# A change to a kernel

A Trainium2 kernel in raw Bass. Each change is traced through the code before it is run; then its result is given, and at the end why.

## The inputs

From the reference program:

~~~python
kernel_name = 'mk_macaron_d1_jaxref_r8_10ed35'
~~~

The reference program's inputs, by name, type and shape:

~~~text
L0_attn_x: float32 [8, 512, 128]
L0_attn_ln_w: float32 [128]
L0_attn_ln_b: float32 [128]
L0_attn_tmk: float32 [128]
L0_attn_tmv: float32 [128]
L0_attn_tmr: float32 [128]
L0_attn_decay_w: float32 [128]
L0_attn_Wk: float32 [128, 128]
L0_attn_Wv: float32 [128, 128]
L0_attn_Wr: float32 [128, 128]
L0_attn_Wo: float32 [128, 128]
L0_ffn_wf: float32 [128, 128]
L0_ffn_uf: float32 [128, 128]
L0_ffn_bf: float32 [128]
L0_ffn_wi: float32 [128, 128]
L0_ffn_ui: float32 [128, 128]
L0_ffn_bi: float32 [128]
L0_ffn_wc: float32 [128, 128]
L0_ffn_uc: float32 [128, 128]
L0_ffn_bc: float32 [128]
L0_ffn_wo: float32 [128, 128]
L0_ffn_uo: float32 [128, 128]
L0_ffn_bo: float32 [128]
L0_ffn_in_c: float32 [128]
~~~

## The kernel

This version passes the check below. Lines that stand in the diff are not repeated here, as marked.

~~~python
from contextlib import ExitStack
import concourse.bass as bass
from concourse import mybir
F32 = mybir.dt.float32
F32R = mybir.dt.float32r
ALU = mybir.AluOpType
ACT = mybir.ActivationFunctionType
P = 128
T = 8
N = 512
NT = N // P
# ... lines 12 to 20 stand in the diff
            return ctx.enter_context(nc.sbuf_tensor(name, shape, dt))
# ... lines 22 to 35 stand in the diff
        minus_half = sb("minus_half", [P, NT])
        bn = sb("bn", [P, 3, 2, NT, 6])
        mv = sb("mv", [P, 3, 2, NT, 2])
        sc = sb("sc", [P, 3, 2, 8, NT])
        y_rows = sb("y_rows", [P, 2, NT, P])
        x_hi, x_lo = sb("x_hi", [P, T, N], F32R), sb("x_lo", [P, T, N], F32R)
# ... lines 42 to 48 stand in the diff
        a = sb("a", [P, N])
        a_hi, a_lo = sb("a_hi", [P, 2, N + 2], F32R), sb("a_lo", [P, 2, N + 2], F32R)
        k_sb, kv, s_sb = sb("k_sb", [P, N]), sb("kv", [P, N]), sb("s_sb", [P, N])
# ... lines 52 to 61 stand in the diff
                S[name] = sem(name)
            return S[name]
        V = {n: v_cols[:, i:i + 1] for i, n in enumerate(VECTORS)}
        gate_bias = [V["bi"], V["bc"], V["bf"]]
        gate_fn = [ACT.Sigmoid, ACT.Tanh, ACT.Sigmoid]
        def wait(eng, name, value):
            if isinstance(value, int) and value <= 0:
                return
            eng.wait_ge(s(name), value)
        def run_slots(eng, slot, first, loop_from, loop_to, last):
            for i in range(first, loop_from):
                slot(i, i % 2)
            if loop_to > loop_from:
                assert (loop_to - loop_from) % 2 == 0 and loop_from % 2 == 0
                if LOOPS:
                    with eng.Fori(loop_from, loop_to - 1, 2) as i:
                        slot(i, 0)
                        slot(i + 1, 1)
                else:
                    for i in range(loop_from, loop_to):
                        slot(i, i % 2)
            for i in range(loop_to, last):
                slot(i, i % 2)
        def flat(tile):
            return tile.rearrange("p n d -> p (n d)")
        block = ctx.enter_context(nc.Block())
        def load_weights(eng, group):
            eng.dma_start(w_t[:, 4 * group:4 * group + 4], weights[:, 4 * group:4 * group + 4]).then_inc(s(f"w{group}_loaded"), 16)
        @block.sync
        def _(sp):
            sp.dma_start(X[:, 0], x[0]).then_inc(s("x0_loaded"), 16)
            load_weights(sp, 0)
            sp.dma_start(X[:, 1], x[1]).then_inc(s("x1_loaded"), 16)
# ... lines 95 to 112 stand in the diff
                                        scale=sc[:, ln, par, scale_at, n:n + 1], bias=sc[:, ln, par, bias_at, n:n + 1])
                i.then_inc(s(done), 1)
            act.wait_ge(s("v_loaded"), 16)
            sc_e.activation(decay[:], V["decay_w"], ACT.Sigmoid).then_inc(s("decay_ready"), 1)
            act.wait_ge(s("w1_loaded"), 16)
            sc_e.activation(flat(wc_hi[:]), flat(w_t[:, 4:8]), ACT.Copy).then_inc(s("wc_hi"), 1)
            def y0(t, par):
                if isinstance(t, int) and t >= T:
                    return
                wait(act, "sc0", t + 1)
                wait(act, "t0", t - 1)
                normalise(y_rows[:, par], X[:, t], 0, par, 1, 3, "y0")
            def hi0(t, par):
                if isinstance(t, int) and t >= T:
                    return
                wait(act, "t0", t + 1)
                sc_e.activation(x_hi[:, t], ps_t[:], ACT.Copy).then_inc(s("x0_hi"), 1)
            y0(0, 0)
            hi0(0, 0)
            y0(1, 1)
            def slot0(t, par):
                for hf in range(2):
                    cols = slice(hf * HALF, (hf + 1) * HALF)
                    for g in range(GATES):
                        wait(act, f"gate1_mm{hf}", GATES * t + g + 1)
# ... lines 138 to 153 stand in the diff
                normalise(z_rows[:, par], x1[:, par], 1, par, 1, 3, "z1")
            def a1(t, par):
# ... lines 156 to 181 stand in the diff
                    wait(act, "kv", t)
                    sc_e.activation(k_sb[:], ps_k[:], ACT.Copy).then_inc(s("k"), 1)
                if before:
                    wait(act, "sc2", tp + 1)
                    wait(act, "t2", tp - 1)
                    normalise(y_rows[:, qpar], X[:, tp], 2, qpar, 1, 3, "y2")
                if now:
# ... lines 189 to 196 stand in the diff
                    sc_e.activation(x_hi[:, qpar], ps_t[:], ACT.Copy).then_inc(s("x2_hi"), 1)
                if nxt:
                    z1(t + 1, qpar)
                    a1(t + 1, qpar)
                if before:
                    for g in range(GATES):
                        wait(act, "gate2_mm", GATES * tp + g + 1)
# ... lines 204 to 223 stand in the diff
            def chain(ops, own, t, done_at):
                for n, op in enumerate(ops):
                    i = op()
                    if n + 1 in done_at:
                        i.then_inc(s(done_at[n + 1]), 1)
                        if n + 1 < len(ops):
                            wait(pool, done_at[n + 1], t + 1)
                    else:
                        i.then_inc(s(own), 1)
                        wait(pool, own, (len(ops) - len(done_at)) * t + n + 1 - sum(d <= n for d in done_at))
            def scalars(ln, t, par, own, done, used):
                mean, var = mv[:, ln, par, :, 0], mv[:, ln, par, :, 1]
                q = [sc[:, ln, par, i] for i in range(8)]
                wait(pool, used, t - 1)
                by, plus = (1.0 + EPS, EPS * EPS) if ln == 1 else (1.0, EPS)
                ops = [
                    lambda: g_e.tensor_scalar(q[0], var, by, plus, ALU.mult, ALU.add),
                    lambda: g_e.tensor_tensor(q[1], q[0], minus_half[:], ALU.pow),
                    lambda: g_e.tensor_scalar(q[2], mean, -1.0, 0.0, ALU.mult, ALU.add),
                    lambda: g_e.tensor_tensor(q[3], q[2], q[1], ALU.mult),
                ]
                if ln == 1:
                    ops += [
                        lambda: g_e.tensor_scalar(q[4], var, 1.0, EPS, ALU.mult, ALU.add),
                        lambda: g_e.tensor_tensor(q[7], q[4], minus_half[:], ALU.pow),
                        lambda: g_e.tensor_tensor(q[6], q[2], q[7], ALU.mult),
                        lambda: g_e.tensor_scalar(q[5], q[7], 1.0, 1.0, ALU.mult, ALU.add),
                    ]
                chain(ops, own, t, {4: done, 8: "sc1b"} if ln == 1 else {4: done})
            def sc0(t, par):
                if isinstance(t, int) and t >= T:
# ... lines 255 to 261 stand in the diff
                    j = t - 1
                    for prev in range(2):
                        i = g_e.tensor_scalar(mix[:, 2 * j + prev], w_t[:, 8 + j], tm_cols[:, 2 * j + prev:2 * j + prev + 1],
                                              0.0, ALU.mult, ALU.add)
                    if j == 2:
                        i.then_inc(s("mix_ready"), 1)
                if t == 5:
                    g_e.tensor_scalar(flat(mix_hi[:]), flat(mix[:]), 1.0, 0.0, ALU.mult, ALU.add).then_inc(s("mix_hi"), 1)
                if t == 6:
                    pool.wait_ge(s("mix_hi"), 1)
                    g_e.tensor_tensor(flat(mix_lo[:]), flat(mix[:]), flat(mix_hi[:]).bitcast(F32), ALU.subtract).then_inc(s("mix_lo"), 1)
            pool.wait_ge(s("w2_loaded"), 16)
            pool.wait_ge(s("tm_ready"), 1)
            def slot0(t, par):
                if t == 5:
                    pool.wait_ge(s("mix_ready"), 1)
                for hf in range(2):
                    cols = slice(hf * HALF, (hf + 1) * HALF)
                    wait(pool, f"gate1_{hf}", GATES * t + 2)
# ... lines 281 to 292 stand in the diff
                for n in range(NT):
# ... lines 294 to 312 stand in the diff
                    scalars(2, tp, qpar, "own2", "sc2", "y2")
                if nxt:
# ... lines 315 to 331 stand in the diff
            def stats(src, ln, t, par, own, done, used):
                wait(dve, used, t - 1)
                for n in range(NT):
                    i = v_e.bn_stats(bn[:, ln, par, n], src[:, n])
                i.then_inc(s(own), 1)
                wait(dve, own, t + 1)
# ... lines 338 to 343 stand in the diff
                stats(X[:, t], 0, t, par, "bn0", "mv0", "sc0")
            def lo0(t, par):
                if isinstance(t, int) and t >= T:
                    return
                wait(dve, "x0_hi", t + 1)
                v_e.tensor_tensor(x_lo[:, t], ps_t[:], x_hi[:, t].bitcast(F32),
                                  ALU.subtract).then_inc(s("x0_lo"), 1)
            v_e.memset(a_hi[:, :, 0:2].bitcast(F32), 0.0)
            v_e.memset(a_lo[:, :, 0:2].bitcast(F32), 0.0).then_inc(s("pad_ready"), 1)
            dve.wait_ge(s("x0_loaded"), 16)
            stats0(0, 0)
            dve.wait_ge(s("v_loaded"), 16)
            v_e.tensor_copy(c[:], V["in_c"].to_broadcast([P, N])).then_inc(s("c_init"), 1)
            dve.wait_ge(s("c_init"), 1)
            v_e.tensor_copy(c_hi[:], c[:]).then_inc(s("c_init"), 1)
            dve.wait_ge(s("c_init"), 2)
            v_e.tensor_tensor(c_lo[:], c[:], c_hi[:].bitcast(F32), ALU.subtract).then_inc(s("c_init"), 1)
            dve.wait_ge(s("w0_loaded"), 16)
            v_e.tensor_copy(flat(wx_hi[:]), flat(w_t[:, 0:4])).then_inc(s("wx_hi"), 1)
            dve.wait_ge(s("wx_hi"), 1)
            v_e.tensor_tensor(flat(wx_lo[:]), flat(w_t[:, 0:4]), flat(wx_hi[:]).bitcast(F32), ALU.subtract).then_inc(s("wx_ready"), 1)
            dve.wait_ge(s("wc_hi"), 1)
            v_e.tensor_tensor(flat(wc_lo[:]), flat(w_t[:, 4:8]), flat(wc_hi[:]).bitcast(F32), ALU.subtract).then_inc(s("wc_ready"), 1)
            for j, name in enumerate(("tmk", "tmv", "tmr")):
                v_e.tensor_copy(tm_cols[:, 2 * j:2 * j + 1], V[name])
                i = v_e.tensor_scalar(tm_cols[:, 2 * j + 1:2 * j + 2], V[name], -1.0, 1.0, ALU.mult, ALU.add)
            i.then_inc(s("tm_ready"), 1)
            lo0(0, 0)
            dve.wait_ge(s("x1_loaded"), 16)
# ... lines 373 to 401 stand in the diff
                wait(dve, "a", t + 1)
                wait(dve, "r_mm", t - 1)
# ... lines 404 to 419 stand in the diff
                    v_e.tensor_tensor(kv[:], ps_v[:], k_sb[:], ALU.mult).then_inc(s("kv"), 1)
                    wait(dve, "kv", t + 1)
# ... lines 422 to 427 stand in the diff
                    v_e.tensor_tensor(ro[:], ps_o[:], r_sb[:], ALU.mult).then_inc(s("ro"), 1)
                if before:
                    wait(dve, "x2_hi", tp + 1)
                    v_e.tensor_tensor(x_lo[:, qpar], ps_t[:], x_hi[:, qpar].bitcast(F32), ALU.subtract).then_inc(s("x2_lo"), 1)
                if now:
                    wait(dve, "t3", t + 1)
                    wait(dve, "res1", t + 1)
                    v_e.tensor_tensor(flat(X[:, t]), ps_o[:], flat(res[:, par]), ALU.add).then_inc(s("x2"), 1)
                if nxt:
                    split_a(t + 1, qpar)
                if now:
                    wait(dve, "x2", t + 1)
                    stats(X[:, t], 2, t, par, "bn2", "mv2", "sc2")
                if before:
                    wait(dve, "gate2", GATES * (tp + 1))
                    v_e.tensor_tensor(fc[:], gate[:, 2], c[:], ALU.mult).then_inc(s("fc2"), 1)
                    wait(dve, "fc2", tp + 1)
                    wait(dve, "ig2", tp + 1)
                    v_e.tensor_tensor(c[:], fc[:], ig[:], ALU.add).then_inc(s("c2"), 1)
                    wait(dve, "c2", tp + 1)
# ... lines 448 to 474 stand in the diff
            def product3(dst, w_hi, w_lo, r_hi, r_lo, start, stop):
                t_e.matmul(dst, w_hi, r_hi, start=start, stop=False)
                t_e.matmul(dst, w_lo, r_hi, start=False, stop=False)
                return t_e.matmul(dst, w_hi, r_lo, start=False, stop=stop)
            def transpose4(dst, src):
                for n in range(NT):
                    i = t_e.transpose(dst[:, n * P:(n + 1) * P], src[:, n], ident[:])
                return i
            pe.wait_ge(s("ident_ready"), 1)
            def t0(t, par):
                if isinstance(t, int) and t >= T:
                    return
# ... lines 487 to 510 stand in the diff
                    for g in range(GATES):
                        wait(pe, f"gate1_{hf}", GATES * (t - 1) + g + 1 if not isinstance(t, int) or t else 0)
                        dst = ps_half[hf][g][:, :HALF]
                        product3(dst, wx_hi[:, g], wx_lo[:, g], x_hi[:, t, cols], x_lo[:, t, cols], True, False)
# ... lines 515 to 536 stand in the diff
                product3(dst, mix_hi[:, 2 * j], mix_lo[:, 2 * j], a_hi[:, par, row], a_lo[:, par, row], True, False)
                product3(dst, mix_hi[:, 2 * j + 1], mix_lo[:, 2 * j + 1], a_hi[:, par, prev], a_lo[:, par, prev],
                         False, True).then_inc(s(done), 1)
# ... lines 540 to 554 stand in the diff
                    mixed(ps_k[:], 0, par, "k_mm")
                    wait(pe, "kv", t)
                    mixed(ps_v[:], 1, par, "v_mm")
                    wait(pe, "xo2", t - 1)
                    mixed(ps_r[:], 2, par, "r_mm")
                    wait(pe, "scan", t + 1)
                    wait(pe, "x2", t)
# ... lines 562 to 567 stand in the diff
                    for g in range(GATES):
                        wait(pe, "gate2", GATES * (tp - 1) + g + 1 if not isinstance(t, int) or tp else 0)
                        product3(ps_gate[g][:], wc_hi[:, g], wc_lo[:, g], c_hi[:], c_lo[:], True, False)
                if now:
                    wait(pe, "ro", t + 1)
                    transpose4(ps_o, ro.rearrange("p (n d) -> p n d", n=NT)).then_inc(s("t3"), 1)
                if nxt:
                    t1(t + 1, qpar)
                if before:
                    wait(pe, "x2_lo", tp + 1)
# ... lines 578 to 593 stand in the diff
    import numpy as np
    import concourse.bacc as bacc
    from concourse.bass_utils import run_bass_kernel_spmd
    nc = bacc.Bacc("TRN2", target_bir_lowering=False, num_devices=1)
    arrays = {}
    def dram(name, array):
        arrays[name] = np.ascontiguousarray(array)
        return nc.dram_tensor(name, arrays[name].shape, mybir.dt.from_np(arrays[name].dtype), kind="ExternalInput").ap()
    x = dram("x", inputs["L0_attn_x"].reshape(T, NT, P, P).transpose(0, 2, 1, 3))
# ... lines 603 to 608 stand in the diff
~~~

## The check

Each version is built for the chip and then run in the instruction-level simulator with its race detector on. The run must end, and the outputs must be finite and agree with the reference within bounds. A version can fail by a data race, a semaphore race, a deadlock, NaN or inf, wrong values, a read of memory that it has not written, or a refusal by the build. The simulator fills memory that was never written with NaN and refuses most reads of bytes that still belong to an earlier tile.

## Change 1, to the kernel above

~~~diff
--- before.py
+++ after.py
@@ -12,9 +12,9 @@
 HALF = N // 2
 EPS = 1e-5
 WEIGHTS = ["wi", "wc", "wf", "wo", "ui", "uc", "uf", "uo", "Wk", "Wv", "Wr", "Wo"]
-VECTORS = ["bi", "bc", "bf", "in_c", "decay_w", "ln_w", "ln_b", "tmk", "tmv", "tmr"]
+VECTORS = ["bi", "bc", "bf", "bo", "in_c", "decay_w", "ln_w", "ln_b", "tmk", "tmv", "tmr"]
 GATES = 3
-def macaron_kernel(nc, x, out, weights, vectors, bo):
+def macaron_kernel(nc, x, out, weights, vectors):
     ctx = ExitStack()
     with ctx:
         def sb(name, shape, dt=F32):
@@ -22,14 +22,13 @@
         def sem(name):
             return ctx.enter_context(nc.semaphore(name))
         X = sb("X", [P, T, NT, P])
-        XO = sb("XO", [P, T, NT, P])
+        H = sb("H", [P, T, N])
         w_t = sb("w_t", [P, len(WEIGHTS), P])
         wx_hi, wx_lo = sb("wx_hi", [P, 4, P], F32R), sb("wx_lo", [P, 4, P], F32R)
         wc_hi, wc_lo = sb("wc_hi", [P, 4, P], F32R), sb("wc_lo", [P, 4, P], F32R)
         mix = sb("mix", [P, 6, P])
         mix_hi, mix_lo = sb("mix_hi", [P, 6, P], F32R), sb("mix_lo", [P, 6, P], F32R)
         v_cols = sb("v_cols", [P, len(VECTORS)])
-        bo_row, ones_row = sb("bo_row", [1, P]), sb("ones_row", [1, P])
         tm_cols = sb("tm_cols", [P, 6])
         decay = sb("decay", [P, 1])
         ident = sb("ident", [P, P])
@@ -42,7 +41,7 @@
         gate = sb("gate", [P, GATES, N])
         ig, fc, c = sb("ig", [P, N]), sb("fc", [P, N]), sb("c", [P, N])
         c_hi, c_lo = sb("c_hi", [P, N], F32R), sb("c_lo", [P, N], F32R)
-        cuo = sb("cuo", [P, NT, P])
+        cuo = sb("cuo", [P, N])
         x1 = sb("x1", [P, 2, NT, P])
         z_rows = sb("z_rows", [P, 2, NT, P])
         res = sb("res", [P, 2, NT, P])
@@ -52,10 +51,13 @@
         r_sb, ro = sb("r_sb", [P, N]), sb("ro", [P, N])
         bank = [ctx.enter_context(nc.psum_tensor(f"bank{i}", [P, N], F32)) for i in range(8)]
         ps_t = bank[0]
-        ps_xo = bank[1:3]
+        ps_h = bank[1:5]
         ps_half = [bank[2:5], bank[5:8]]
         ps_k, ps_v, ps_r, ps_o = bank[1], bank[2], bank[3], bank[4]
         ps_gate = bank[5:8]
+        ps_last = bank[3], bank[4]
+        ps_out = bank[0], bank[1]
+        LAST = list(range(T - 2, T)) + list(range(T - 2))
         S = {}
         def s(name):
             if name not in S:
@@ -95,18 +97,15 @@
             for t in range(2, T):
                 sp.dma_start(X[:, t], x[t]).then_inc(s("x_loaded"), 16)
             load_weights(sp, 2)
-            def store(t, _):
-                wait(sp, "out_ready", t + 1)
+            for n, t in enumerate(LAST):
+                sp.wait_ge(s("out_ready"), n + 1)
                 sp.dma_start(out[t], X[:, t]).then_inc(s("stored"), 16)
-            for t in range(T):
-                store(t, 0)
             sp.wait_ge(s("stored"), 16 * T)
         @block.scalar
         def _(act):
             sc_e = nc.scalar
             act.dma_start(v_cols[:], vectors).then_inc(s("v_loaded"), 16)
             load_weights(act, 1)
-            act.dma_start(bo_row[:], bo.rearrange("(a n) -> a n", a=1)).then_inc(s("bo_loaded"), 16)
             def normalise(dst, src, ln, par, scale_at, bias_at, done):
                 for n in range(NT):
                     i = sc_e.activation(dst[:, n], src[:, n], ACT.Identity,
@@ -138,16 +137,18 @@
                         wait(act, f"ig1_{hf}" if g < 2 else f"fc1_{hf}", t)
                         sc_e.activation(gate[:, g, cols], ps_half[hf][g][:, :HALF], gate_fn[g],
                                         bias=gate_bias[g]).then_inc(s(f"gate1_{hf}"), 1)
-                    if hf == 0:
-                        hi0(t + 1, 1 - par)
-                y0(t + 2, par)
-            run_slots(act, slot0, 0, 2, T - 2, T)
-            def xo1(t):
-                wait(act, "xo1_mm", t + 1)
-                sc_e.activation(flat(XO[:, t]), ps_xo[t % 2][:], ACT.Copy).then_inc(s("xo1"), 1)
+                    if hf == 0 and isinstance(t, int) and t == 0:
+                        hi0(1, 1)
+                        y0(2, 0)
+                    elif hf == 0:
+                        hi0(t + 2, par)
+                if isinstance(t, int) and t == 0:
+                    hi0(2, 0)
+                y0(t + 3, 1 - par)
+            run_slots(act, slot0, 0, 2, T - 4, T)
             def tanh1(t):
-                wait(act, "hpre1", t)
-                sc_e.activation(flat(XO[:, t]), flat(XO[:, t]), ACT.Tanh).then_inc(s("h1"), 1)
+                wait(act, "h1_mm", t + 1)
+                sc_e.activation(H[:, t], ps_h[t % 4][:], ACT.Tanh, bias=V["bo"]).then_inc(s("h1"), 1)
             def z1(t, par):
                 wait(act, "sc1", t + 1)
                 wait(act, "t1", t - 1)
@@ -156,26 +157,17 @@
                 wait(act, "t1", t + 1)
                 wait(act, "a_lo", t)
                 sc_e.activation(a[:], ps_t[:], ACT.Identity, scale=V["ln_w"], bias=V["ln_b"]).then_inc(s("a"), 1)
-            xo1(0)
-            wait(act, "cuo1_mm", 1)
-            sc_e.activation(flat(cuo[:]), bank[3][:], ACT.Copy).then_inc(s("cuo1"), 1)
-            xo1(1)
-            act.wait_ge(s("hpre1_first"), 1)
-            tanh1(0)
-            xo1(2)
-            xo1(3)
-            tanh1(1)
-            xo1(4)
-            xo1(5)
+            for t in range(5):
+                tanh1(t)
             z1(0, 0)
-            xo1(6)
+            tanh1(5)
             a1(0, 0)
-            xo1(7)
+            tanh1(6)
+            tanh1(7)
             def slot1(t, par):
                 tp, qpar = t - 1, 1 - par
                 now = not (isinstance(t, int) and t >= T)
                 nxt = not (isinstance(t, int) and t + 1 >= T)
-                nxt2 = not (isinstance(t, int) and t + 2 >= T)
                 before = not (isinstance(t, int) and t < 1)
                 if now:
                     wait(act, "k_mm", t + 1)
@@ -189,8 +181,6 @@
                     wait(act, "r_mm", t + 1)
                     wait(act, "ro", t)
                     sc_e.activation(r_sb[:], ps_r[:], ACT.Sigmoid).then_inc(s("r"), 1)
-                if nxt2:
-                    tanh1(t + 2)
                 if before:
                     wait(act, "t2", tp + 1)
                     wait(act, "xo2_mm", tp - 1)
@@ -204,20 +194,23 @@
                         wait(act, "ig2" if g < 2 else "fc2", tp)
                         sc_e.activation(gate[:, g], ps_gate[g][:], gate_fn[g],
                                         bias=gate_bias[g]).then_inc(s("gate2"), 1)
-                    wait(act, "xo2_mm", tp + 1)
-                    sc_e.activation(flat(XO[:, tp]), ps_r[:], ACT.Copy).then_inc(s("xo2"), 1)
+                    if not (isinstance(t, int) and tp >= T - 2):
+                        wait(act, "xo2_mm", tp + 1)
+                        sc_e.activation(H[:, tp], ps_r[:], ACT.Copy).then_inc(s("xo2"), 1)
             run_slots(act, slot1, 0, 2, 6, T + 1)
             wait(act, "cuo2_mm", 1)
-            sc_e.activation(flat(cuo[:]), bank[1][:], ACT.Copy).then_inc(s("cuo2"), 1)
-            for t in range(T):
+            sc_e.activation(cuo[:], bank[5][:], ACT.Copy).then_inc(s("cuo2"), 1)
+            for t in range(T - 2, T):
+                wait(act, "h2_mm", t - T + 3)
+                sc_e.activation(H[:, t], ps_last[t - T + 2][:], ACT.Tanh, bias=V["bo"]).then_inc(s("h2"), 1)
+            for t in range(T - 2):
                 wait(act, f"hpre2_{t % 2}", t // 2 + 1)
-                sc_e.activation(flat(XO[:, t]), flat(XO[:, t]), ACT.Tanh).then_inc(s("h2"), 1)
+                sc_e.activation(H[:, t], H[:, t], ACT.Tanh, bias=V["bo"]).then_inc(s("h2"), 1)
         @block.gpsimd
         def _(pool):
             g_e = nc.gpsimd
             g_e.memset(ident[:], 0.0).then_inc(s("pool_init"), 1)
             g_e.memset(minus_half[:], -0.5).then_inc(s("pool_init"), 1)
-            g_e.memset(ones_row[:], 1.0).then_inc(s("ones_ready"), 1)
             pool.wait_ge(s("pool_init"), 2)
             g_e.affine_select(out=ident[:], in_=ident[:], compare_op=ALU.not_equal, fill=1.0,
                               base=0, pattern=[[-1, P]], channel_multiplier=1).then_inc(s("ident_ready"), 1)
@@ -255,7 +248,7 @@
                     return
                 wait(pool, "mv0", t + 1)
                 scalars(0, t, par, "own0", "sc0", "y0")
-            for t in range(2):
+            for t in range(3):
                 sc0(t, t % 2)
             def mix_part(t):
                 if t in (1, 2, 3):
@@ -281,12 +274,9 @@
                     wait(pool, f"c1_{hf}", t)
                     g_e.tensor_tensor(ig[:, cols], gate[:, 0, cols], gate[:, 1, cols],
                                       ALU.mult).then_inc(s(f"ig1_{hf}"), 1)
-                    if hf == 0:
-                        sc0(t + 2, par)
-                        mix_part(t)
-            run_slots(pool, slot0, 0, 2, T - 2, T)
-            def hpre(t, done):
-                g_e.tensor_tensor(flat(XO[:, t]), flat(XO[:, t]), flat(cuo[:]), ALU.add).then_inc(s(done), 1)
+                sc0(t + 3, 1 - par)
+                mix_part(t)
+            run_slots(pool, slot0, 0, 2, 2, T)
             def res1(t, par):
                 wait(pool, "sc1b", t + 1)
                 wait(pool, "x2", t - 1)
@@ -294,19 +284,12 @@
                     i = g_e.tensor_scalar(res[:, par, n], x1[:, par, n], sc[:, 1, par, 5, n:n + 1],
                                           sc[:, 1, par, 6, n:n + 1], ALU.mult, ALU.add)
                 i.then_inc(s("res1"), 1)
-            wait(pool, "cuo1", 1)
-            wait(pool, "xo1", 2)
-            hpre(1, "hpre1")
             wait(pool, "mv1", 1)
             scalars(1, 0, 0, "own1", "sc1", "z1")
             res1(0, 0)
-            wait(pool, "xo1", 3)
-            hpre(2, "hpre1")
             def slot1(t, par):
                 tp, qpar = t - 1, 1 - par
                 nxt = not (isinstance(t, int) and t + 1 >= T)
-                nxt2 = not (isinstance(t, int) and t + 2 >= T)
-                nxt3 = not (isinstance(t, int) and t + 3 >= T)
                 before = not (isinstance(t, int) and t < 1)
                 if before:
                     wait(pool, "mv2", tp + 1)
@@ -315,17 +298,14 @@
                     wait(pool, "mv1", t + 2)
                     scalars(1, t + 1, qpar, "own1", "sc1", "z1")
                     res1(t + 1, qpar)
-                if nxt3:
-                    wait(pool, "xo1", t + 4)
-                    hpre(t + 3, "hpre1")
                 if before:
                     wait(pool, "gate2", GATES * tp + 2)
                     wait(pool, "c2", tp)
                     g_e.tensor_tensor(ig[:], gate[:, 0], gate[:, 1], ALU.mult).then_inc(s("ig2"), 1)
-            run_slots(pool, slot1, 0, 2, 4, T + 1)
+            run_slots(pool, slot1, 0, 2, 6, T + 1)
             wait(pool, "cuo2", 1)
-            for t in range(0, T, 2):
-                hpre(t, "hpre2_0")
+            for t in (1, 3, 5):
+                g_e.tensor_tensor(H[:, t], H[:, t], cuo[:], ALU.add).then_inc(s("hpre2_1"), 1)
         @block.vector
         def _(dve):
             v_e = nc.vector
@@ -338,6 +318,14 @@
                 for n in range(NT):
                     i = v_e.bn_aggr(mv[:, ln, par, n], bn[:, ln, par, n])
                 i.then_inc(s(done), 1)
+            def bn_part(src, ln, par, n, own):
+                i = v_e.bn_stats(bn[:, ln, par, n], src[:, n])
+                if n == NT - 1:
+                    i.then_inc(s(own), 1)
+            def aggregate_part(ln, par, n, done):
+                i = v_e.bn_aggr(mv[:, ln, par, n], bn[:, ln, par, n])
+                if n == NT - 1:
+                    i.then_inc(s(done), 1)
             def stats0(t, par):
                 if isinstance(t, int) and t >= T:
                     return
@@ -373,29 +361,48 @@
             stats0(1, 1)
             dve.wait_ge(s("x_loaded"), 16 * (T - 2))
             stats0(2, 0)
+            dve.wait_ge(s("sc0"), 2)
+            stats0(3, 1)
             def slot0(t, par):
+                ahead = not (isinstance(t, int) and t + 4 >= T)
                 for hf in range(2):
                     cols = slice(hf * HALF, (hf + 1) * HALF)
+                    def between(n):
+                        if ahead and hf == 0:
+                            bn_part(X[:, t + 4], 0, par, n, "bn0")
+                        elif ahead and n < 2:
+                            aggregate_part(0, par, 2 * n, "mv0")
+                            aggregate_part(0, par, 2 * n + 1, "mv0")
+                    if ahead:
+                        if hf == 0:
+                            wait(dve, "sc0", t + 3)
+                        else:
+                            wait(dve, "bn0", t + 5)
                     wait(dve, f"gate1_{hf}", GATES * (t + 1))
                     v_e.tensor_tensor(fc[:, cols], gate[:, 2, cols], c[:, cols], ALU.mult).then_inc(s(f"fc1_{hf}"), 1)
+                    between(0)
                     wait(dve, f"fc1_{hf}", t + 1)
                     wait(dve, f"ig1_{hf}", t + 1)
                     v_e.tensor_tensor(c[:, cols], fc[:, cols], ig[:, cols], ALU.add).then_inc(s(f"c1_{hf}"), 1)
+                    between(1)
                     wait(dve, f"c1_{hf}", t + 1)
                     v_e.tensor_copy(c_hi[:, cols], c[:, cols]).then_inc(s(f"c1_hi{hf}"), 1)
+                    between(2)
                     wait(dve, f"c1_hi{hf}", t + 1)
                     v_e.tensor_tensor(c_lo[:, cols], c[:, cols], c_hi[:, cols].bitcast(F32),
                                       ALU.subtract).then_inc(s(f"c1_lo{hf}"), 1)
-                    if hf == 0:
-                        lo0(t + 1, 1 - par)
-                stats0(t + 3, 1 - par)
+                    between(3)
+                    if hf == 0 and isinstance(t, int) and t == 0:
+                        lo0(1, 1)
+                lo0(t + 2, par)
             run_slots(dve, slot0, 0, 2, T - 4, T)
             def front1(t, par):
-                wait(dve, "h1", t + 1)
+                wait(dve, "th", t + 1)
                 wait(dve, "res1", t - 1)
                 wait(dve, "z1", t - 1)
-                v_e.scalar_tensor_tensor(out=flat(x1[:, par]), in0=flat(XO[:, t]), scalar=0.5, in1=flat(X[:, t]),
+                v_e.scalar_tensor_tensor(out=flat(x1[:, par]), in0=ps_t[:], scalar=0.5, in1=flat(X[:, t]),
                                          op0=ALU.mult, op1=ALU.add).then_inc(s("x1"), 1)
+            def stats1(t, par):
                 wait(dve, "x1", t + 1)
                 stats(x1[:, par], 1, t, par, "bn1", "mv1", "sc1b")
             def split_a(t, par):
@@ -404,16 +411,16 @@
                 v_e.tensor_copy(a_hi[:, par, 2:], a[:]).then_inc(s("a_hi"), 1)
                 wait(dve, "a_hi", t + 1)
                 v_e.tensor_tensor(a_lo[:, par, 2:], a[:], a_hi[:, par, 2:].bitcast(F32), ALU.subtract).then_inc(s("a_lo"), 1)
-            dve.wait_ge(s("cuo1"), 1)
-            dve.wait_ge(s("xo1"), 1)
-            v_e.tensor_tensor(flat(XO[:, 0]), flat(XO[:, 0]), flat(cuo[:]), ALU.add).then_inc(s("hpre1_first"), 1)
             front1(0, 0)
+            stats1(0, 0)
             def slot1(t, par):
                 tp, qpar = t - 1, 1 - par
                 now = not (isinstance(t, int) and t >= T)
                 nxt = not (isinstance(t, int) and t + 1 >= T)
                 nxt2 = not (isinstance(t, int) and t + 2 >= T)
                 before = not (isinstance(t, int) and t < 1)
+                if nxt2:
+                    front1(t + 2, par)
                 if now:
                     wait(dve, "k", t + 1)
                     wait(dve, "v_mm", t + 1)
@@ -422,6 +429,9 @@
                     wait(dve, "o_mm", t)
                     v_e.tensor_tensor_scan(s_sb[:], decay[:, 0:1].to_broadcast([P, N]), kv[:], 0.0,
                                            ALU.mult, ALU.add).then_inc(s("scan"), 1)
+                if nxt2:
+                    stats1(t + 2, par)
+                if now:
                     wait(dve, "o_mm", t + 1)
                     wait(dve, "r", t + 1)
                     wait(dve, "t3", t)
@@ -448,27 +458,27 @@
                     v_e.tensor_copy(c_hi[:], c[:]).then_inc(s("c2_hi"), 1)
                     wait(dve, "c2_hi", tp + 1)
                     v_e.tensor_tensor(c_lo[:], c[:], c_hi[:].bitcast(F32), ALU.subtract).then_inc(s("c2_lo"), 1)
-                if nxt2:
-                    front1(t + 2, par)
-            dve.wait_ge(s("cuo1_mm"), 1)
+            front1(1, 1)
+            stats1(1, 1)
+            dve.wait_ge(s("h1_mm"), T)
             v_e.tensor_copy(c[:], V["in_c"].to_broadcast([P, N])).then_inc(s("c_init"), 1)
             dve.wait_ge(s("c_init"), 4)
             v_e.tensor_copy(c_hi[:], c[:]).then_inc(s("c_init"), 1)
             dve.wait_ge(s("c_init"), 5)
             v_e.tensor_tensor(c_lo[:], c[:], c_hi[:].bitcast(F32), ALU.subtract).then_inc(s("c_init"), 1)
-            front1(1, 1)
             split_a(0, 0)
             run_slots(dve, slot1, 0, 2, 6, T + 1)
             dve.wait_ge(s("cuo2"), 1)
             def hpre2(t):
-                v_e.tensor_tensor(flat(XO[:, t]), flat(XO[:, t]), flat(cuo[:]), ALU.add).then_inc(s("hpre2_1"), 1)
-            hpre2(1)
-            for t in range(T):
-                if t % 2 == 0 and t + 3 < T:
-                    hpre2(t + 3)
-                wait(dve, "h2", t + 1)
-                v_e.scalar_tensor_tensor(out=flat(X[:, t]), in0=flat(XO[:, t]), scalar=0.5, in1=flat(X[:, t]),
+                v_e.tensor_tensor(H[:, t], H[:, t], cuo[:], ALU.add).then_inc(s("hpre2_0"), 1)
+            hpre2(0)
+            hpre2(2)
+            for n, t in enumerate(LAST):
+                wait(dve, "th2", n + 1)
+                v_e.scalar_tensor_tensor(out=flat(X[:, t]), in0=ps_out[n % 2][:], scalar=0.5, in1=flat(X[:, t]),
                                          op0=ALU.mult, op1=ALU.add).then_inc(s("out_ready"), 1)
+                if n == 1:
+                    hpre2(4)
         @block.tensor
         def _(pe):
             t_e = nc.tensor
@@ -487,24 +497,13 @@
                 wait(pe, "y0", t + 1)
                 wait(pe, "x0_lo", t)
                 transpose4(ps_t, y_rows[:, par]).then_inc(s("t0"), 1)
-            def project_rows(dst, t, done):
-                for n in range(NT):
-                    rows = slice(n * P, (n + 1) * P)
-                    i = product3(dst[:, rows], x_hi[:, t, rows], x_lo[:, t, rows], wx_hi[:, 3], wx_lo[:, 3], True, True)
-                i.then_inc(s(done), 1)
-            def final_c(dst, done):
-                for n in range(NT):
-                    rows = slice(n * P, (n + 1) * P)
-                    product3(dst[:, rows], c_hi[:, rows], c_lo[:, rows], wc_hi[:, 3], wc_lo[:, 3], True, False)
-                    i = t_e.matmul(dst[:, rows], ones_row[:], bo_row[:], start=False, stop=True)
-                i.then_inc(s(done), 1)
             t0(0, 0)
             pe.wait_ge(s("wx_ready"), 1)
             pe.wait_ge(s("wc_ready"), 1)
             pe.wait_ge(s("c_init"), 3)
-            pe.wait_ge(s("ones_ready"), 1)
             def slot0(t, par):
                 wait(pe, "x0_lo", t + 1)
+                first = isinstance(t, int) and t == 0
                 for hf in range(2):
                     cols = slice(hf * HALF, (hf + 1) * HALF)
                     wait(pe, f"c1_lo{hf}", t)
@@ -515,22 +514,38 @@
                         product3(dst, wc_hi[:, g], wc_lo[:, g], c_hi[:, cols], c_lo[:, cols], False, True)\
                             .then_inc(s(f"gate1_mm{hf}"), 1)
                     if hf == 0:
-                        t0(t + 1, 1 - par)
+                        t0(1, 1) if first else t0(t + 2, par)
+                if first:
+                    t0(2, 0)
             run_slots(pe, slot0, 0, 2, T - 2, T)
-            def xo1(t):
-                wait(pe, "xo1", t - 1)
-                project_rows(ps_xo[t % 2], t, "xo1_mm")
+            def out1(t):
+                wait(pe, "h1", t - 3)
+                product3(ps_h[t % 4][:], wx_hi[:, 3], wx_lo[:, 3], x_hi[:, t], x_lo[:, t], True, False)
+                if t == 0:
+                    pe.wait_ge(s("c1_lo0"), T)
+                    pe.wait_ge(s("c1_lo1"), T)
+                product3(ps_h[t % 4][:], wc_hi[:, 3], wc_lo[:, 3], c_hi[:], c_lo[:], False, True).then_inc(s("h1_mm"), 1)
+            def th(t):
+                wait(pe, "h1", t + 1)
+                if isinstance(t, int) and t < 2:
+                    wait(pe, "x1", t)
+                else:
+                    wait(pe, "a", t)
+                transpose4(ps_t, H[:, t].rearrange("p (n d) -> p n d", n=NT)).then_inc(s("th"), 1)
+            pe.wait_ge(s("gate1_0"), GATES * T)
+            out1(0)
             pe.wait_ge(s("gate1_1"), GATES * T)
-            xo1(0)
-            pe.wait_ge(s("c1_lo0"), T)
-            pe.wait_ge(s("c1_lo1"), T)
-            pe.wait_ge(s("bo_loaded"), 16)
-            final_c(bank[3], "cuo1_mm")
-            for t in range(1, 6):
-                xo1(t)
+            th(0)
+            out1(1)
+            th(1)
+            for t in range(2, 7):
+                out1(t)
             def t1(t, par):
                 wait(pe, "z1", t + 1)
-                wait(pe, "x2_lo", t - 1)
+                if isinstance(t, int) and t < 2:
+                    wait(pe, "x1", t + 2)
+                else:
+                    wait(pe, "x2_lo", t - 1)
                 transpose4(ps_t, z_rows[:, par]).then_inc(s("t1"), 1)
             def mixed(dst, j, par, done):
                 row, prev = slice(2, N + 2), slice(1, N + 1)
@@ -540,15 +555,17 @@
             t1(0, 0)
             pe.wait_ge(s("pad_ready"), 1)
             pe.wait_ge(s("mix_lo"), 1)
-            xo1(6)
-            xo1(7)
-            pe.wait_ge(s("xo1"), T)
+            out1(7)
+            pe.wait_ge(s("h1"), T)
             pe.wait_ge(s("c_init"), 6)
             def slot1(t, par):
                 tp, qpar = t - 1, 1 - par
                 now = not (isinstance(t, int) and t >= T)
                 nxt = not (isinstance(t, int) and t + 1 >= T)
+                nxt2 = not (isinstance(t, int) and t + 2 >= T)
                 before = not (isinstance(t, int) and t < 1)
+                if nxt2:
+                    th(t + 2)
                 if now:
                     wait(pe, "a_lo", t + 1)
                     wait(pe, "k", t)
@@ -562,6 +579,7 @@
                     t_e.matmul(ps_o[:], w_t[:, 11], s_sb[:], start=True, stop=True).then_inc(s("o_mm"), 1)
                 if before:
                     wait(pe, "y2", tp + 1)
+                    wait(pe, "x1", t + 3 if not isinstance(t, int) else min(t + 3, T))
                     wait(pe, "a", t + 1 if not isinstance(t, int) else min(t + 1, T))
                     transpose4(ps_t, y_rows[:, qpar]).then_inc(s("t2"), 1)
                     wait(pe, "c2_lo", tp)
@@ -578,16 +596,28 @@
                     for g in range(GATES):
                         product3(ps_gate[g][:], wx_hi[:, g], wx_lo[:, g], x_hi[:, qpar], x_lo[:, qpar], False, True)\
                             .then_inc(s("gate2_mm"), 1)
+                    last = isinstance(t, int) and tp >= T - 2
+                    if last and tp == T - 1:
+                        wait(pe, "x2", T)
                     wait(pe, "r", t + 1 if not isinstance(t, int) else min(t + 1, T))
-                    project_rows(ps_r, qpar, "xo2_mm")
+                    if last and tp == T - 2:
+                        wait(pe, "xo2", T - 2)
+                    product3(ps_last[tp - T + 2][:] if last else ps_r[:], wx_hi[:, 3], wx_lo[:, 3],
+                             x_hi[:, qpar], x_lo[:, qpar], True, False if last else True).then_inc(s("xo2_mm"), 1)
             run_slots(pe, slot1, 0, 2, 6, T + 1)
             pe.wait_ge(s("c2_lo"), T)
-            final_c(bank[1], "cuo2_mm")
+            product3(bank[5][:], wc_hi[:, 3], wc_lo[:, 3], c_hi[:], c_lo[:], True, True).then_inc(s("cuo2_mm"), 1)
+            for last in ps_last:
+                product3(last[:], wc_hi[:, 3], wc_lo[:, 3], c_hi[:], c_lo[:], False, True).then_inc(s("h2_mm"), 1)
+            for n, t in enumerate(LAST):
+                wait(pe, "h2", n + 1)
+                wait(pe, "out_ready", n - 1)
+                transpose4(ps_out[n % 2], H[:, t].rearrange("p (n d) -> p n d", n=NT)).then_inc(s("th2"), 1)
 LOOPS = False
 _WEIGHTS = {"wi": "L0_ffn_wi", "wc": "L0_ffn_wc", "wf": "L0_ffn_wf", "wo": "L0_ffn_wo",
             "ui": "L0_ffn_ui", "uc": "L0_ffn_uc", "uf": "L0_ffn_uf", "uo": "L0_ffn_uo",
             "Wk": "L0_attn_Wk", "Wv": "L0_attn_Wv", "Wr": "L0_attn_Wr", "Wo": "L0_attn_Wo"}
-_VECTORS = {"bi": "L0_ffn_bi", "bc": "L0_ffn_bc", "bf": "L0_ffn_bf", "in_c": "L0_ffn_in_c",
+_VECTORS = {"bi": "L0_ffn_bi", "bc": "L0_ffn_bc", "bf": "L0_ffn_bf", "bo": "L0_ffn_bo", "in_c": "L0_ffn_in_c",
             "decay_w": "L0_attn_decay_w", "ln_w": "L0_attn_ln_w", "ln_b": "L0_attn_ln_b",
             "tmk": "L0_attn_tmk", "tmv": "L0_attn_tmv", "tmr": "L0_attn_tmr"}
 def kernel(**inputs):
@@ -603,6 +633,6 @@
     weights = dram("weights", np.stack([inputs[_WEIGHTS[k]] for k in WEIGHTS]).transpose(2, 0, 1))
     vectors = dram("vectors", np.stack([inputs[_VECTORS[k]] for k in VECTORS], axis=1))
     out = nc.dram_tensor("out", (T, P, NT, P), F32, kind="ExternalOutput").ap()
-    macaron_kernel(nc, x, out, weights, vectors, dram("bo", inputs["L0_ffn_bo"]))
+    macaron_kernel(nc, x, out, weights, vectors)
     r = run_bass_kernel_spmd(nc, [arrays], core_ids=[0])
     return np.ascontiguousarray(r.results[0]["out"].transpose(0, 2, 1, 3)).reshape(T, N, P)
~~~

### Trace

1. Hunks in order.
- Header, signature: "bo" joins VECTORS; the `bo` argument goes.
- Buffers: XO [P,T,NT,P] becomes H [P,T,N]; bo_row and ones_row go; cuo becomes [P,N].
- PSUM: ps_h = banks 1..4, ps_last = banks 3,4, ps_out = banks 0,1; LAST = 6,7,0..5.
- sync: stores follow LAST on `out_ready`.
- ACT phase 0: hi0 now two ahead, y0 three ahead. Phase 1: xo1 goes, `tanh1` reads ps_h into H, semaphores `h1_mm`, `h1`. Tail: `h2_mm`, `h2`.
- Pool: sc0 three ahead, mix_part at slot end, hpre moves goes, final adds for 1,3,5.
- DVE: bn_part and aggregate_part interleaved; front1 reads ps_t, waits `th`; stats1 split off; tail on `th2`.
- PE: t0 two ahead, new out1, th, new waits in t1 and slot1, new final projections and transposes.
- Host: bo goes into the vectors.

2. Space and operands. XO and H are both 16 KiB per partition; two small rows leave and v_cols gains 4 bytes, so growth is nil. `bias=V["bo"]` reads v_cols column 3 on ACT, which passed `act.wait_ge(s("v_loaded"), 16)` earlier on its queue. front1 takes `in0=ps_t[:]` from PSUM and in1 from SBUF; the Trainium skill (PSUM page) allows VectorE at most one tensor input from PSUM, so it is legal. The transposes write fp32 from H to fp32 banks.

3. Do the phase 0 lookaheads block? LOOPS is False, so every t is an int. Pool runs sc0(0..2); sc0(2) needs mv0 >= 3 and y0 >= 1. DVE passes stats0(2), then `dve.wait_ge(s("sc0"), 2)`, then stats0(3). DVE slot 0 waits sc0 >= 3, met by Pool before its slot 0. For slot t, Pool has given t+3 before the slot begins. bn_part handles tile t+4 in the first half, and the second half waits bn0 >= t+5: stats0 gave 4 increments, and slot 0 gives the fifth. aggregate_part covers n = 0,1 and then 2,3, and mv0 rises once. Slots 0..3 bring mv0 to 8. sc0(4) in Pool slot 1 needs mv0 >= 5, given in DVE slot 0. This closes.

4. Does bn or mv reuse race? bn_part(t+4) overwrites parity t%2, last aggregated for t+2; sc0 >= t+3 implies Pool had seen mv0 >= t+3 and had read mv. Closed by `wait(dve, "sc0", t + 3)`.

5. ps_t in phase 0. PE order: t0(0), t0(1) in slot 0, t0(2) at its end, t0(3) in slot 1. t0(2) waits y0 >= 3 and x0_lo >= 2. ACT gives y0(2) right after hi0(1), and DVE gives lo0(1) after its first half. hi0(2) waits t0 >= 3 after ACT's second-half gates, and these need only x0_lo >= 1 through PE slot 0. A middle trip, t=3: t0(5) waits x0_lo >= 5; lo0(4) was issued at the end of DVE slot 2, after x0_hi >= 5 from ACT's hi0(4) in slot 2, which needed t0(4) in PE slot 2. The last tile, t0(7), falls in slot 5. No cycle. y_rows: y0(t+3) waits t0 >= t+2, so its parity's earlier transpose, t+1, is done.

6. Banks on entering phase 1. out1(0) writes bank 1, idle in phase 0. out1(1) to out1(3) write banks 2..4, after `pe.wait_ge(s("gate1_0"), GATES * T)`. out1(t) waits h1 >= t-3, exactly the reader of bank t%4's former tile. The c product waits both c1_lo counts at 8. th(0) writes bank 0 after PE slot 7's x0_lo >= 8, which itself follows x0_hi. th(1) waits x1 >= 1, i.e. front1(0) has read. Clean.

7. Does the prelude reach slot1? ACT runs tanh1(0..4), z1(0), tanh1(5), a1(0), tanh1(6), tanh1(7). PE's t1(0) waits z1 >= 1 and x1 >= 2. DVE issues front1(0), stats1(0), front1(1), stats1(1); front1(1) needs th >= 2, already issued by PE. Pool gives sc1 after mv1 >= 1, so z1(0) proceeds. t1(0) then gives t1 = 1, and a1(0) gives a = 1. out1(7) needs h1 >= 4. h1 reaches 8, h1_mm reaches 8, DVE resets c and c_init reaches 6. Everything enters slot1, with a = 1 and t1 = 1.

8. PE slot1(0). Its first action is `if nxt2:` with `th(t + 2)`, hence th(2). Inside:
 `wait(pe, "h1", t + 1)` asks h1 >= 3, met.
 The argument is 2, not below 2, so `wait(pe, "a", t)` asks a >= 2.
Who makes a = 2? The increment is in a1, one per call: `sc_e.activation(a[:], ps_t[:], ...).then_inc(s("a"), 1)`. Calls are a1(0,0) and, in ACT slot1(t), `a1(t + 1, qpar)`. So the second is a1(1), in ACT slot 0. It first does `wait(act, "t1", t + 1)` with argument 1, asking t1 >= 2.

9. Could t1 already be 2? Its increment is only in PE's t1: t1(0,0) before the slots, and `t1(t + 1, qpar)` under `if nxt:` in slot1. That second call is later than th(2) in the same PE slot 0 and on the same queue. A TensorE wait blocks what follows, and the LDWEIGHTS pull-ahead of the TensorE page does not carry a transpose past an earlier one. So th(2) waits for a1(1), a1(1) waits for t1(1), and t1(1) stands behind th(2).

10. Is the count perhaps misread, with another increment of "a"? Other uses agree with one per tile: split_a(t) waits a >= t+1, and t2 in slot t waits a >= min(t+1, T), its meaning being that a1(t) is done. When slot t begins the count can be only t+1, while th(t+2) asks t+2. At t=0 that is 1 against 2. No printed line adds another increment.

11. Do the other engines confirm? ACT slot1(0) waits k_mm >= 1; the `mixed(ps_k[:], 0, par, "k_mm")` of tile 0 is also behind th(2), so ACT stops even earlier. DVE slot1(0) begins with front1(2), asking th >= 3, also behind it. Pool slot 0 waits mv1 >= 2, given by stats1(1), and can finish scalars; its res1(1) needs x2 >= 0 only, so it runs on and later stops at mv2. None of them can raise a.

12. Remaining places, briefly. t2 waits x1 >= min(t+3, T), consistent with front1(t+2) reading ps_t first. The tail's ps_last writes banks 3 and 4 after r and x2 waits; ps_out waits `out_ready` n-1. These lie past the stop and do not matter for the first failure.

13. Weighing. Steps 3 to 7 leave no race before slot1 in the printed lines. The cycle of steps 8 and 9 does not depend on timing: every schedule reaches th(2) with a = 1. The forecast is that PE, ACT and DVE stand still at the start of the second phase, a deadlock.

Verdict before the run: it deadlocks (chance of passing: 3 in 100).

### Result

The version deadlocked.

~~~text
DeadlockException: Deadlock detected!
simulate(): machine quiescent with 50 timeline(s) still parked — deadlock:
  core 0 I-1298: parked on SemWait { wait: SyncWait { sync_type: semaphore, id: 181, ant_name: Some("th"), wait_mode: sem_ge_imm, wait_value: Some(3), wait_reg: None }, receive_overhead_ns: 11 }
  core 0 I-2200: parked on SemWait { wait: SyncWait { sync_type: semaphore, id: 128, ant_name: Some("a"), wait_mode: sem_ge_imm, wait_value: Some(2), wait_reg: None }, receive_overhead_ns: 29 }
~~~

## Trying a fix

Step 8 found it, and step 9 closed the cycle: I-2200 is th(2) asking a >= 2, I-1298 is front1(2) asking th >= 3. Bank 0's preceding reader is a1(t) for th(t + 2), count t + 1, so th needs its argument minus one.

~~~diff
--- before.py
+++ after.py
@@ -531,5 +531,5 @@
                     wait(pe, "x1", t)
                 else:
-                    wait(pe, "a", t)
+                    wait(pe, "a", t - 1)
                 transpose4(ps_t, H[:, t].rearrange("p (n d) -> p n d", n=NT)).then_inc(s("th"), 1)
             pe.wait_ge(s("gate1_0"), GATES * T)
~~~

Slot t now asks a >= t + 1, given by a1(t) after t1(t) of the preceding slot, so th(2) needs only a1(0). This still protects ps_t, because t1(t) is its last writer before th(t + 2). The following waits on x1, x2_lo and a come out satisfiable through slot 8, and the tail counts close. The remaining risk is a fault in left-out lines or the tail, neither of which has run yet. Chance of passing: 88 in 100.

The patched version passed the check.

The run confirms that the patched program ends with outputs within bounds; it was not run on a chip. The patch cures the fault and gives up nothing of the change. "Neither of which has run yet" is false for left-out lines of the first phase: reaching `front1(2)` means that they had run.

## Why change 1 failed

The deciding rule comes from the kernel's counts: a wait placed before the reuse of `ps_t` should ask for the reader of its latest tile, and no reader further on. When `th(t + 2)` opens slot t, that reader is `a1(t)`.

Before the change no transpose opened the slot. `front1` read `XO` in SBUF, and bank 0 carried only `t1` and `t2` in this phase. There `t2` stood first and asked `a` for min(t+1, T), which `a1(t)` of the preceding slot had given.

A chip would hang too: the Trainium skill's page on debugging hangs names unsatisfiable semaphore waits as a cause (not run).

The trace in hindsight. The forecast was right, and by the real cause. Steps 8 and 9 decided it, and step 10 confirmed the count.

Step 11 is false in "res1(1) needs x2 >= 0 only": `res1` also has `wait(pool, "sc1b", t + 1)`, which is sc1b >= 2, given by Pool's own `scalars`.

Step 5 is false in "these need only x0_lo >= 1": `t0(1, 1)` stands between the halves on PE and also asks y0 >= 2, which ACT's `y0(1, 1)` gives before the slots.

Neither changes the outcome. The result fits step 7's claim that the prelude reaches `slot1`. Step 12's places lie past the stop; the patched version supports them only in the simulator.

To carry over. When a transpose into a shared PSUM bank is moved to the start of a pipelined slot, compare its wait value with the count already reached there. Check that the next increment does not depend on an instruction behind it on the same queue.
